# A change to a kernel

A Trainium2 kernel in raw Bass. Each change is traced through the code before it is run; then its result is given, and at the end why.

## The reference

~~~python
import numpy as np
import jax
import jax.numpy as jnp
def _softmax(x, axis=-1):
    return jax.nn.softmax(x, axis=axis)
def _gelu(x):
    return jax.nn.gelu(x, approximate=True)
def _silu(x):
    return jax.nn.silu(x)
def _sigmoid(x):
    return jax.nn.sigmoid(x)
def _layernorm(x, axis=-1, eps=1e-05):
    m = jnp.mean(x, axis=axis, keepdims=True)
    v = jnp.var(x, axis=axis, keepdims=True)
    return (x - m) / jnp.sqrt(v + eps)
def _scatter_add(tgt, idx, src, axis=0):
    return tgt.at[idx].add(src)
def _segment_sum(src, seg, n):
    return jax.ops.segment_sum(src, seg, n)
kernel_name = 'mk_adj_resnorm_d1_adj_r2_cd0312'
def setup_inputs(seed: int=0):
    np.random.seed(seed)
    _w = jnp.asarray
    def _rec_inputs():
        import jax
        import jax.numpy as jnp
        _gk = jax.random.key(seed)
        x = -0.000929 + 1 * jax.random.normal(jax.random.fold_in(_gk, 1), (2048, 256), jnp.float32)
        _a = jax.random.bernoulli(jax.random.fold_in(_gk, 2), 0.00390625, (2048, 2048))
        _af = _a.astype(jnp.float32)
        _af = _af * jax.random.uniform(jax.random.fold_in(_gk, 3), (2048, 2048), jnp.float32, 0.05, 5.22011)
        adj = _af
        return (x, adj)
    x, adj = _rec_inputs()
    def _L0_gnn_setup():
        import jax, jax.numpy as jnp
        import numpy as np
        N = 1024
        HID = 256
        H = 8
        key = jax.random.key(seed)
        ks = jax.random.split(key, 8)
        x = jax.random.normal(ks[0], (N, HID), dtype=jnp.float32)
        sp = jax.random.normal(ks[1], (N, N), dtype=jnp.float32)
        zero_mask = jax.random.uniform(ks[2], (N, N)) < 0.2
        spatial_encoding = jnp.where(zero_mask, 0.0, sp)
        edge_encoding = jax.random.normal(ks[3], (N, N), dtype=jnp.float32)
        s = 1.0 / np.sqrt(HID)
        Wq = jax.random.normal(ks[4], (HID, HID * H), dtype=jnp.float32) * s
        Wk = jax.random.normal(ks[5], (HID, HID * H), dtype=jnp.float32) * s
        Wv = jax.random.normal(ks[6], (HID, HID * H), dtype=jnp.float32) * s
        Wout = jax.random.normal(ks[7], (HID * H, HID), dtype=jnp.float32) * (1.0 / np.sqrt(HID * H))
        return {'x': x, 'spatial_encoding': spatial_encoding, 'edge_encoding': edge_encoding, 'Wq': Wq, 'Wk': Wk, 'Wv': Wv, 'Wout': Wout}
    _L0_gnn_all = _L0_gnn_setup()
    _L0_gnn_in = {k: v for k, v in _L0_gnn_all.items() if k in ('Wq', 'Wk', 'Wv', 'Wout')}
    del _L0_gnn_all
    return {'x': x, 'adj': adj, 'L0_gnn_Wq': _L0_gnn_in['Wq'], 'L0_gnn_Wk': _L0_gnn_in['Wk'], 'L0_gnn_Wv': _L0_gnn_in['Wv'], 'L0_gnn_Wout': _L0_gnn_in['Wout']}
def reference(x, adj, L0_gnn_Wq, L0_gnn_Wk, L0_gnn_Wv, L0_gnn_Wout):
    import jax
    import jax.numpy as jnp
    def _L0_gnn_ref(x, spatial_encoding, edge_encoding, Wq, Wk, Wv, Wout):
        import jax, jax.numpy as jnp
        import numpy as np
        N = 1024
        HID = 256
        H = 8
        n, d = x.shape
        h = Wq.shape[1] // d
        scale = d ** (-0.5)
        q = (x @ Wq).reshape(h, n, d)
        k = (x @ Wk).reshape(h, n, d)
        v = (x @ Wv).reshape(h, n, d)
        a = jnp.einsum('hnd,hmd->hnm', q, k) * scale
        a = a + spatial_encoding + edge_encoding
        mask = spatial_encoding == 0.0
        a = jnp.where(mask, -1000000.0, a)
        a = jax.nn.softmax(a, axis=-1)
        a = jnp.where(mask, 0.0, a)
        out = jnp.einsum('hnm,hmd->hnd', a, v)
        out = out.transpose(1, 0, 2).reshape(n, h * d)
        return out @ Wout
    x = _layernorm(x + _L0_gnn_ref(x, adj, adj, L0_gnn_Wq, L0_gnn_Wk, L0_gnn_Wv, L0_gnn_Wout), axis=-1)
    return x
_drawn_inputs = setup_inputs
def setup_inputs(seed=0):
    import zlib
    import numpy as np
    out = dict(_drawn_inputs(seed))
    spreads = {}
    factors = {}
    for name, (base, spread) in spreads.items():
        noise = np.random.default_rng([zlib.crc32(name.encode()), seed]).standard_normal(out[name].shape)
        drawn = base * np.exp(spread * noise) if base else spread * noise
        out[name] = jnp.asarray(drawn.astype(out[name].dtype))
    for name, factor in factors.items():
        out[name] = (out[name] * factor).astype(out[name].dtype)
    return out
~~~

## The kernel

This version passes the check below. Parts that the changes do not touch are left out, as marked.

~~~python
from contextlib import ExitStack
import concourse.bass as bass
from concourse import mybir
F32 = mybir.dt.float32
F32R = mybir.dt.float32r
U8 = mybir.dt.uint8
ALU = mybir.AluOpType
ACT = mybir.ActivationFunctionType
AX_X = mybir.AxisListType.X
P = 128
BANK = 512
HI, LO = 0, 1
BIG = 2.0 ** 100
FLOOR = -1.0e6
NO_FLOOR = -(2.0 ** 120)
LOWEST = -3.0e38
EPS = 1e-5
QUAD, QUADS = 32, 4
LAG = 3
RING = 6
SLOTS = 5
LO_EVERY = 2
def graph_attention_layernorm(nc, x, adj, wq, wk, wv, wout, out):
    N, D = x.shape
    H = wq.shape[1] // D
    C = N // (N // H)
    R = N // H
    KC = D // P
    HALVES = R // P
    TILES = C * HALVES
    BANKS = N // BANK
    TPB = BANK // P
    CHUNKS = N // P
    ALL = H * TILES
    SCALE = float(D) ** -0.5
    assert C == H and KC == 2 and HALVES == 2 and BANKS == 4 and BANK == KC * R and TILES == 16
    with ExitStack() as ctx:
        def sem(name):
            return ctx.enter_context(nc.semaphore(name))
        def sbuf(name, shape, dt=F32, where=ctx):
            return where.enter_context(nc.sbuf_tensor(name, shape, dt))
        m_dram = nc.dram_tensor("m_dram", [TILES, P, N], F32, kind="Internal").ap()
        y_acc = sbuf("y_acc", [P, TILES, D])
        ident = sbuf("ident", [P, P])
        k_split = sbuf("k_split", [P, 2, KC, N], F32R)
        v_split = sbuf("v_split", [P, CHUNKS, 2, D], F32R)
        q_split = [sbuf(f"q_split{i}", [P, 2, KC, R], F32R) for i in range(2)]
        vt_split = [sbuf(f"vt_split{i}", [P, 2, KC, R], F32R) for i in range(2)]
        before = ExitStack()
        raw_places = []
        for i in range(SLOTS + 1):
            sbuf(f"high_place{i}", [P, KC, D], where=before)
            raw_places.append(sbuf(f"raw_w{i}", [P, KC, D], where=before))
        sbuf("high_place_x", [P, HALVES, D], where=before)
        raw_x = sbuf("raw_x", [P, HALVES, D], where=before)
        raw_slot, raw_wout = raw_places[:SLOTS], raw_places[SLOTS]
        before.close()
        w_slot = [sbuf(f"w_slot{i}", [P, 2, KC, D], F32R) for i in range(SLOTS)]
        w_out = sbuf("w_out", [P, 2, KC, D], F32R)
        x_t = sbuf("x_t", [P, 2, KC, R], F32R)
        m_sb = [sbuf(f"m_sb{i}", [P, N]) for i in range(2)]
        t_p = sbuf("t_p", [P, N])
        blocks = [sbuf(f"blocks{i}", [P, N]) for i in range(2)]
        p_turned = sbuf("p_turned", [P, N])
        p_split = [sbuf(f"p_split{i}", [P, 2, N], F32R) for i in range(2)]
        ONE_PLACE = TILES - 2
        adj_place = [blocks[1][:, i * BANK:(i + 1) * BANK] for i in range(BANKS)]
        def turned_place(tau):
            return blocks[(tau - ONE_PLACE + 1) % 2 if tau >= ONE_PLACE else 0]
        def turned_before(tau):
            return tau - 1 if tau < ONE_PLACE else tau - 2 if tau > ONE_PLACE else None
        by_pool, by_dve = {}, {}
        for a in range(TILES * BANKS):
            t, q = divmod(a, BANKS)
            kind = by_pool if q in ((2,) if t == 0 else (1, 2, 3)) else by_dve
            kind[a] = len(kind) + 1
        def mark_before(a):
            earlier = [e for e in by_pool if e < a and e % BANKS % 2 == a % BANKS % 2]
            return max(earlier) if earlier else None
        zero_mark = [sbuf(f"zero_mark{i}", [P, BANK], U8) for i in range(3)]
        small = sbuf("small", [P, 180])
        taken = [0]
        def part_of_small(n):
            taken[0] += n
            return small[:, taken[0] - n:taken[0]]
        maxima = part_of_small(TILES * (BANKS + 1)).rearrange("p (t b) -> p t b", t=TILES)
        neg_max, row_sum, floor_exp, rdenom, count, no_mask = (part_of_small(TILES) for _ in range(6))
        chunk_count = part_of_small(BANKS)
        ln = sbuf("ln", [P, 144])
        bn = ln[:, 0:6]
        mean_var = ln[:, 8:8 + 2 * TILES].rearrange("p (t s) -> p t s", s=2)
        var_eps, std, rstd, newton, inv = (ln[:, 64 + i * TILES:64 + (i + 1) * TILES] for i in range(5))
        y_bank = [ctx.enter_context(nc.psum_tensor(f"y_bank{i}", [P, BANK], F32)) for i in range(2)]
        bank = [ctx.enter_context(nc.psum_tensor(f"bank{i}", [P, BANK], F32)) for i in range(RING)]
        ident_filled, ident_ready = sem("ident_filled"), sem("ident_ready")
        x_loaded = sem("x_loaded")
        w_loaded = [sem(f"w_loaded{i}") for i in range(SLOTS)]
        w_hi, w_lo = sem("w_hi"), sem("w_lo")
        wout_loaded, wout_hi, wout_lo = sem("wout_loaded"), sem("wout_hi"), sem("wout_lo")
        y_loaded = [sem(f"y_loaded{i}") for i in range(2)]
        projected, proj_hi = sem("projected"), sem("proj_hi")
        scores_done = sem("scores_done")
        emptied = [sem(f"emptied{i}") for i in range(RING)]
        max_ready, exp_done, floor_done = sem("max_ready"), sem("exp_done"), sem("floor_done")
        turned = sem("turned")
        shuffled = [sem(f"shuffled{i}") for i in range(QUADS)]
        p_hi, p_lo = sem("p_hi"), sem("p_lo")
        denom_ready, rdenom_ready = sem("denom_ready"), sem("rdenom_ready")
        y_done, y_half, y_added = sem("y_done"), sem("y_half"), sem("y_added")
        adj_loaded = [sem(f"adj_loaded{i}") for i in range(4)]
        marked, m_scaled, m_by_pool, m_by_dve = sem("marked"), sem("m_scaled"), sem("m_by_pool"), sem("m_by_dve")
        counted, floor_part, floors = sem("counted"), sem("floor_part"), sem("floors")
        m_stored = [sem(f"m_stored{i}") for i in range(2)]
        m_loaded = [sem(f"m_loaded{i}") for i in range(2)]
        bn_ready, mv_ready, ln_var, ln_std = sem("bn_ready"), sem("mv_ready"), sem("ln_var"), sem("ln_std")
        ln_step, normed, stored = sem("ln_step"), sem("normed"), sem("stored")
        adj_rows = adj.rearrange("(f p c) j -> c f p j", f=HALVES, c=C)
        x_pairs = x.rearrange("(f p c) e -> c p f e", f=HALVES, c=C)
        out_tokens = out.rearrange("(f p c) e -> f p c e", f=HALVES, c=C)
        y_tokens = y_acc[:].rearrange("p (c f) e -> p f c e", f=HALVES)
        TERMS = [(a, b, k) for k in range(KC) for a, b in ((HI, HI), (HI, LO), (LO, HI))]
        home, nth, fills = {}, {}, [0] * RING
        def give_home(key):
            r = len(home) % RING
            fills[r] += 1
            home[key] = (r, fills[r])
            if key[0] != "s":
                nth[key] = len(nth)
        w_order = {}
        def in_order(key):
            give_home(key)
            if key[0] in ("k", "q", "vt"):
                w_order[key] = len(w_order)
        LAST_Q = 2 * (C - 2)
        TURN_X = LAST_Q + 1
        FIRST_V = {(0, 3): (("vt", 0), ("vt", 1)), (1, 0): (("v", 0), ("vt", 2)), (1, 1): (("v", 1), ("vt", 3)),
                   (1, 2): (("v", 2), ("vt", 4)), (1, 3): (("v", 3), ("vt", 5)), (2, 0): (("v", 4), ("vt", 6)),
                   (2, 1): (("v", 5), ("vt", 7)), (2, 2): (("v", 6),), (2, 3): (("v", 7),)}
        LATER_V = {(1, 2): (("vt", 0),), (1, 3): (("vt", 1),), (2, 0): (("v", 0), ("vt", 2), ("v", 1), ("vt", 3)),
                   (2, 1): (("v", 2), ("vt", 4)), (2, 2): (("v", 3), ("vt", 5)), (2, 3): (("v", 4), ("vt", 6)),
                   (3, 0): (("v", 5), ("vt", 7)), (3, 1): (("v", 6), ("v", 7))}
        FIRST_K = {(0, 0): (4, 5), (0, 1): (6, 7)}
        NEXT_K = {(TILES - 1, 0): (0,), (TILES - 1, 1): (1, 2), (TILES - 1, 2): (3, 4), (TILES - 1, 3): (5, 6)}
        def due(tau, b):
            h, t = divmod(tau, TILES)
            if h >= H:
                return
            for c in FIRST_K.get((t, b), ()) if h == 0 else ((C - 1,) if (t, b) == (0, 0) else ()):
                yield "k", h, c
            if t % 2 == 0 and t <= LAST_Q and b == (2 if tau == 0 else 1):
                yield "q", h, t // 2 + 1
            for kind, c in (LATER_V if h else FIRST_V).get((t, b), ()):
                yield kind, h, c
            if h + 1 < H:
                if (t, b) == (TURN_X, 3):
# ... lines 156 to 160 left out
        def keys_due(tau):
            return tau % TILES == TILES - 1 and tau < ALL - 1
        START = (("k", 0, 0), ("k", 0, 1), ("q", 0, 0), ("k", 0, 2), ("k", 0, 3))
        in_order(("x", 0))
        for key in START:
            in_order(key)
        for tau in range(ALL):
# ... lines 168 to 172 left out
        W_FROM = {"k": wk, "q": wq, "vt": wv}
        LAST_TILES = ALL - 2
        EARLY_NORM = TILES - 4
        NORM_PARTS = [slice(0, EARLY_NORM), slice(EARLY_NORM, TILES - 2), slice(TILES - 2, TILES)]
        FIRST_NORM = slice(0, 3)
        def q_slot(h, c):
            return q_split[(h * C + c) % 2]
        def halves(bank_ap):
            return bank_ap[:].rearrange("p (o r) -> p o r", o=2)
        def place_of(key, part):
            kind, h = key[0], key[1]
            if kind == "x":
                return x_t[:, part]
            if kind == "k":
                return k_split[:, part, :, key[2] * R:(key[2] + 1) * R]
            if kind == "q":
                return q_slot(h, key[2])[:, part]
            if kind == "vt":
                return vt_split[key[2] % 2][:, part]
            return v_split[:, key[2] * HALVES:(key[2] + 1) * HALVES, part, :]
        def w_of(key):
            return w_slot[w_order[key] % SLOTS]
        def w_columns(n):
            kind, _, c = w_keys[n]
            return W_FROM[kind].rearrange("(k p) n -> p k n", p=P)[:, :, c * D:(c + 1) * D]
        def rows_of(w, h):
            return w[h * R:(h + 1) * R, :].rearrange("(a p) e -> p a e", p=P)
        def quad(i):
            return slice(i * QUAD, (i + 1) * QUAD)
        def m_piece(a):
            t, q = divmod(a, BANKS)
            rows = BANK // C
            return m_sb[t % 2][:].rearrange("p (c r) -> p c r", c=C)[:, :, q * rows:(q + 1) * rows]
        def moved_by_sync(tau):
            return QUADS - 1 if tau < ALL - 1 else QUADS // 2
        def by_chunk(ap):
            return ap.rearrange("p (j i b) -> p j i b", i=QUADS, b=QUAD)
        with nc.Block() as block:
            @block.sync
            def _(sp):
                def load_x(h):
                    if h:
                        sp.wait_ge(projected, nth["q", h - 1, C - 1] + 1)
                    sp.dma_start(raw_x[:], rows_of(x, h)).then_inc(x_loaded, 16)
                def load_w(n):
                    sp.dma_start(raw_slot[n % SLOTS][:], w_columns(n)).then_inc(w_loaded[n % SLOTS], 16)
                def load_wout(h):
                    if h:
                        sp.wait_ge(projected, nth["v", h - 1, C - 1] + 1)
                    sp.dma_start(raw_wout[:], rows_of(wout, h)).then_inc(wout_loaded, 16)
                def m_of(a):
                    if a in by_pool:
                        sp.wait_ge(m_by_pool, by_pool[a])
                    else:
                        sp.wait_ge(m_by_dve, by_dve[a])
                def load_adj(t, q):
                    if t >= TILES:
                        return
                    if t:
                        m_of((t - 1) * BANKS + q)
                    sp.dma_start(adj_place[q], adj_rows[t // 2, t % 2][:, q * BANK:(q + 1) * BANK]
                                 ).then_inc(adj_loaded[q], 16)
                def store_m(t):
                    for a in (t * BANKS, t * BANKS + 2, t * BANKS + 3):
                        m_of(a)
                    if t >= 2:
                        sp.wait_ge(m_stored[t % 2], 16 * (t // 2))
                    sp.dma_start(m_dram[t], m_sb[t % 2][:]).then_inc(m_stored[t % 2], 16)
                def load_y(c):
                    if c >= 2:
                        sp.wait_ge(y_loaded[c % 2], 16 * (c // 2))
                    sp.dma_start(y_acc[:, c * HALVES:(c + 1) * HALVES], x_pairs[c]).then_inc(y_loaded[c % 2], 16)
                def shuffle(tau, i):
                    if i == 0:
                        sp.wait_ge(turned, tau + 1)
                    if tau:
                        sp.wait_ge(p_lo, 4 * (tau - 1) + i + 1)
                    for j in range(moved_by_sync(tau)):
                        sp.dma_start(p_turned[quad(j), i * BANK:(i + 1) * BANK],
                                     turned_place(tau)[quad(i), j * BANK:(j + 1) * BANK]).then_inc(shuffled[i], 16)
                load_x(0)
                load_w(1)
# ... lines 255 to 281 left out
                def store_out(first, stop):
                    for f in range(HALVES):
                        sp.dma_start(out_tokens[f][:, first:stop], y_tokens[:, f, first:stop]).then_inc(stored, 16)
# ... lines 285 to 293 left out
            def _(pe):
                def own(key):
                    r, fill = home[key]
                    if fill > 1:
                        pe.wait_ge(emptied[r], fill - 1)
                    return bank[r]
                def wait_emptied(key):
                    r, fill = home[key]
                    pe.wait_ge(emptied[r], fill)
                def project(key, left, right):
                    dst = own(key)
                    for o in range(2):
                        for i, (a, b, k) in enumerate(TERMS):
                            mm = nc.tensor.matmul(dst[:, o * R:(o + 1) * R], left[:, a, k, o * P:(o + 1) * P],
                                                  right[:, b, k, :], start=(i == 0), stop=(i == len(TERMS) - 1))
                    mm.then_inc(projected, 1)
                def project_x(key):
                    wait_emptied(("x", key[1]))
                    pe.wait_ge(w_lo, w_order[key] + 1)
                    project(key, w_of(key), x_t)
                def project_v(key):
                    kind, h, c = key
                    pe.wait_ge(wout_lo, h + 1)
                    wait_emptied(("vt", h, c))
                    project(key, vt_split[c % 2], w_out)
                def turn_x(h):
                    dst = own(("x", h))
                    pe.wait_ge(x_loaded, 16 * (h + 1))
                    for kc in range(KC):
                        for f in range(HALVES):
                            mm = nc.tensor.transpose(dst[:, kc * R + f * P:kc * R + (f + 1) * P],
                                                     raw_x[:, f, kc * P:(kc + 1) * P], ident[:])
                    mm.then_inc(projected, 1)
                def scores(tau, b):
# ... lines 328 to 336 left out
                    for i, (a, kk, k) in enumerate(TERMS):
                        mm = nc.tensor.matmul(dst[:], q[:, a, k, f * P:(f + 1) * P],
                                              k_split[:, kk, k, b * BANK:(b + 1) * BANK],
                                              start=(i == 0), stop=(i == len(TERMS) - 1))
                    mm.then_inc(scores_done, 1)
                def values_hi(tau, g):
# ... lines 343 to 354 left out
                def values_lo(tau, first, last):
                    y = y_bank[tau % 2]
                    if first == 0:
                        pe.wait_ge(p_lo, 4 * (tau + 1))
                    for j in range(TPB * first, TPB * (last + 1)):
                        mm = nc.tensor.matmul(y[:, 0:D], p_split[tau % 2][:, LO, j * P:(j + 1) * P],
                                              v_split[:, j, HI], start=False, stop=(j == CHUNKS - 1))
                    if last == BANKS - 1:
                        mm.then_inc(y_done, 1)
                def values(tau, g):
                    values_hi(tau, g)
                    if tau % TILES == TILES - 1 and tau < ALL - 1:
                        values_lo(tau, g, g)
                    elif g % LO_EVERY == LO_EVERY - 1:
                        values_lo(tau, g + 1 - LO_EVERY, g)
# ... lines 370 to 373 left out
                for tau in range(ALL + LAG):
                    for g in range(BANKS):
# ... lines 376 to 379 left out
                        for key in due(tau, g):
                            if key[0] == "x":
                                turn_x(key[1])
                            elif key[0] == "v":
                                project_v(key)
                            else:
                                project_x(key)
                    if LAST_TILES <= tau < ALL:
                        for g in range(BANKS):
                            values(tau - LAG, g)
            @block.gpsimd
            def _(pool):
                nc.gpsimd.memset(t_p[:, 0:P], 1.0).then_inc(ident_filled, 1)
                pool.wait_ge(ident_filled, 1)
                nc.gpsimd.affine_select(out=ident[:], in_=t_p[:, 0:P], compare_op=ALU.is_equal, fill=0.0, base=0,
                                        pattern=[[-1, P]], channel_multiplier=1).then_inc(ident_ready, 1)
                split = [0]
                def lo_w(upto):
                    while split[0] < min(upto, len(w_keys)):
                        n = split[0]
                        split[0] = n + 1
                        w = w_slot[n % SLOTS]
                        pool.wait_ge(w_hi, n + 1)
                        nc.gpsimd.tensor_tensor(w[:, LO], raw_slot[n % SLOTS][:], w[:, HI].bitcast(F32),
                                                ALU.subtract).then_inc(w_lo, 1)
                def lo_wout(h):
                    pool.wait_ge(wout_hi, h + 1)
                    nc.gpsimd.tensor_tensor(w_out[:, LO], raw_wout[:], w_out[:, HI].bitcast(F32),
                                            ALU.subtract).then_inc(wout_lo, 1)
                def lo_p(tau, i):
                    hi, lo = (by_chunk(p_split[tau % 2][:, part])[:, :, i, :] for part in (HI, LO))
                    pool.wait_ge(p_hi, 4 * tau + i + 1)
                    nc.gpsimd.tensor_tensor(lo, p_turned[:, i * BANK:(i + 1) * BANK].rearrange(
                        "p (j b) -> p j b", b=QUAD), hi.bitcast(F32), ALU.subtract).then_inc(p_lo, 1)
                def add_adj(t, q):
                    a = t * BANKS + q
                    pool.wait_ge(m_scaled, by_pool[a])
                    nc.gpsimd.tensor_tensor(m_piece(a), m_piece(a), adj_place[q].rearrange("p (r c) -> p c r", c=C),
                                            ALU.add).then_inc(m_by_pool, 1)
                lo_w(3)
                for key in START:
                    lo_w(w_order[key] + 4)
                    if key == START[2]:
                        add_adj(0, 2)
                for tau in range(ALL + LAG):
                    t = tau % TILES
                    for b in range(BANKS):
                        if keys_due(tau) and b < 2:
                            for key in due(tau, b):
                                lo_w(w_order[key] + 3)
                        if 2 <= tau < ALL + 2 and b < 2:
                            lo_p(tau - 2, 2 * b)
                            if tau < ALL + 1:
                                lo_p(tau - 2, 2 * b + 1)
                        if tau + 1 < TILES and b:
                            add_adj(t + 1, b)
                        for key in due(tau, b):
                            if key in w_order:
                                lo_w(w_order[key] + 3)
                        if t == 0 and tau < ALL and b == (1 if tau == 0 else BANKS - 1):
                            lo_wout(tau // TILES)
            @block.scalar
            def _(act):
                split = [0]
                def hi_w(upto):
                    while split[0] < min(upto, len(w_keys)):
                        n = split[0]
                        split[0] = n + 1
                        w = w_slot[n % SLOTS]
                        act.wait_ge(w_loaded[n % SLOTS], 16 * (n // SLOTS + 1))
                        nc.scalar.activation(w[:, HI], raw_slot[n % SLOTS][:], ACT.Copy).then_inc(w_hi, 1)
                def load_w(n):
                    if n < len(w_keys):
                        if n >= SLOTS:
                            act.wait_ge(projected, nth[w_keys[n - SLOTS]] + 1)
                        act.dma_start(raw_slot[n % SLOTS][:], w_columns(n)).then_inc(w_loaded[n % SLOTS], 16)
                def hi_wout(h):
                    act.wait_ge(wout_loaded, 16 * (h + 1))
                    nc.scalar.activation(w_out[:, HI], raw_wout[:], ACT.Copy).then_inc(wout_hi, 1)
                def hi_of(key):
                    act.wait_ge(projected, nth[key] + 1)
                    nc.scalar.activation(place_of(key, HI), halves(bank[home[key][0]]), ACT.Copy,
                                         scale=SCALE / 2 if key[0] == "q" else 1.0).then_inc(proj_hi, 1)
                def exp_tile(tau):
                    t = tau % TILES
                    act.wait_ge(max_ready, tau + 1)
                    nc.scalar.activation(t_p[:], t_p[:], ACT.Exp, bias=neg_max[:, t:t + 1], scale=1.0,
                                         accum_out=row_sum[:, t:t + 1]).then_inc(exp_done, 1)
                    nc.scalar.activation(floor_exp[:, t:t + 1], maxima[:, t, BANKS:BANKS + 1], ACT.Exp,
                                         bias=neg_max[:, t:t + 1], scale=1.0).then_inc(floor_done, 1)
                def hi_p(tau, i):
                    if i == 0 and tau >= 2:
                        act.wait_ge(y_done, tau - 1)
                    act.wait_ge(shuffled[i], 64 * (tau + 1))
                    nc.scalar.activation(by_chunk(p_split[tau % 2][:, HI])[:, :, i, :],
                                         p_turned[:, i * BANK:(i + 1) * BANK].rearrange("p (j b) -> p j b", b=QUAD),
                                         ACT.Copy).then_inc(p_hi, 1)
                def sqrt_of(part, tiles):
                    act.wait_ge(ln_var, part + 1)
                    nc.scalar.activation(std[:, tiles], var_eps[:, tiles], ACT.Sqrt).then_inc(ln_std, 1)
                def load_m(tau):
                    if tau < TILES + 2:
                        act.wait_ge(m_stored[tau % 2], 16 * TILES // 2)
                    act.dma_start(m_sb[tau % 2][:], m_dram[tau % TILES]).then_inc(m_loaded[tau % 2], 16)
                def scale_mark(t, q):
                    a = t * BANKS + q
                    if t >= 2:
                        act.wait_ge(m_stored[t % 2], 16 * (t // 2))
                        act.wait_ge(max_ready, t - 1)
                    act.wait_ge(marked, a + 1)
                    nc.scalar.activation(m_piece(a), zero_mark[q % 2][:].rearrange("p (r c) -> p c r", c=C), ACT.Copy,
                                         scale=-BIG).then_inc(m_scaled, 1)
                def shuffle(tau, i):
                    if i == 0:
                        act.wait_ge(turned, tau + 1)
                    if tau:
                        act.wait_ge(p_lo, 4 * (tau - 1) + i + 1)
                    for j in range(moved_by_sync(tau), QUADS):
                        act.dma_start(p_turned[quad(j), i * BANK:(i + 1) * BANK],
                                      turned_place(tau)[quad(i), j * BANK:(j + 1) * BANK]).then_inc(shuffled[i], 16)
                def projected_of(tau, b):
                    for key in due(tau, b):
                        hi_of(key)
                        if key in w_order:
                            load_w(w_order[key] + SLOTS)
                            hi_w(w_order[key] + 3)
                load_w(0)
                hi_w(1)
                hi_of(("x", 0))
                hi_w(3)
                for key in START:
                    hi_of(key)
                    load_w(w_order[key] + SLOTS)
                    hi_w(w_order[key] + 4)
                    if key == START[2]:
                        scale_mark(0, 2)
                for tau in range(ALL + LAG):
                    h, t = divmod(tau, TILES)
                    if 1 <= tau <= ALL:
                        exp_tile(tau - 1)
                    if TILES <= tau + 1 < ALL:
                        load_m(tau + 1)
                    for b in range(BANKS):
                        if keys_due(tau) and b < 2:
                            projected_of(tau, b)
                        if 2 <= tau < ALL + 2 and b < 2:
                            hi_p(tau - 2, 2 * b)
                            hi_p(tau - 2, 2 * b + 1)
                        if tau + 1 < TILES and b:
                            scale_mark(t + 1, b)
                        if not (keys_due(tau) and b < 2):
                            projected_of(tau, b)
                        if tau == ALL and b == 1:
                            sqrt_of(0, NORM_PARTS[0])
                        if 1 <= tau <= ALL and b == 2:
                            for i in range(QUADS):
                                shuffle(tau - 1, i)
                        if t == 0 and tau < ALL and b == (1 if tau == 0 else BANKS - 1):
                            hi_wout(h)
                sqrt_of(1, NORM_PARTS[1])
                sqrt_of(2, NORM_PARTS[2])
            @block.vector
            def _(dve):
                def lo_of(key):
                    r = home[key][0]
                    dve.wait_ge(proj_hi, nth[key] + 1)
                    hi = place_of(key, HI).bitcast(F32)
                    if key[0] == "q":
                        nc.vector.scalar_tensor_tensor(out=place_of(key, LO), in0=halves(bank[r]), scalar=SCALE / 2,
                                                       in1=hi, op0=ALU.mult, op1=ALU.subtract
                                                       ).then_inc(emptied[r], 1)
                    else:
                        nc.vector.tensor_tensor(place_of(key, LO), halves(bank[r]), hi, ALU.subtract
                                                ).then_inc(emptied[r], 1)
                def score(tau, b):
                    r, t = home["s", tau, b][0], tau % TILES
                    dve.wait_ge(scores_done, BANKS * tau + b + 1)
                    if b == 0 and tau >= TILES:
                        dve.wait_ge(m_loaded[tau % 2], 16 * (tau // 2 - TILES // 2 + 1))
                    if b == 0 and tau:
                        dve.wait_ge(turned, tau)
                    if tau < TILES and b == 0:
                        dve.wait_ge(m_by_pool, max(n for a, n in by_pool.items() if a // BANKS == tau))
                        dve.wait_ge(m_by_dve, max(n for a, n in by_dve.items() if a // BANKS == tau))
                    nc.vector.tensor_tensor_reduce(out=t_p[:, b * BANK:(b + 1) * BANK], in0=bank[r][:],
                                                   in1=m_sb[tau % 2][:, b * BANK:(b + 1) * BANK], scale=2.0,
                                                   scalar=LOWEST, op0=ALU.add, op1=ALU.max,
                                                   accum_out=maxima[:, t, b:b + 1]).then_inc(emptied[r], 1)
                def row_max(tau):
                    t = tau % TILES
                    for b in range(BANKS):
                        r, fill = home["s", tau, b]
                        dve.wait_ge(emptied[r], fill)
                    if tau < TILES:
                        dve.wait_ge(floors, tau + 1)
                    nc.vector.tensor_reduce(neg_max[:, t:t + 1], maxima[:, t], AX_X, ALU.max,
                                            negate=True).then_inc(max_ready, 1)
                def turn(tau):
                    if tau and turned_before(tau) is not None:
                        for i in range(QUADS):
                            dve.wait_ge(shuffled[i], 64 * (turned_before(tau) + 1))
                    elif tau:
                        dve.wait_ge(m_by_pool, len(by_pool))
                        dve.wait_ge(m_by_dve, len(by_dve))
                    dve.wait_ge(exp_done, tau + 1)
                    nc.vector.transpose(turned_place(tau)[:].rearrange("p (q j b) -> p j q b", q=QUADS, b=QUAD),
                                        t_p[:].rearrange("p (j q b) -> p j q b", q=QUADS, b=QUAD)
                                        ).then_inc(turned, 1)
                def denominator(tau):
                    t = tau % TILES
                    dve.wait_ge(floor_done, tau + 1)
                    nc.vector.tensor_scalar(row_sum[:, t:t + 1], floor_exp[:, t:t + 1], count[:, t:t + 1],
                                            row_sum[:, t:t + 1], ALU.mult, ALU.add).then_inc(denom_ready, 1)
                    dve.wait_ge(denom_ready, tau + 1)
                    nc.vector.reciprocal(rdenom[:, t:t + 1], row_sum[:, t:t + 1]).then_inc(rdenom_ready, 1)
                def add_y(tau):
                    t = tau % TILES
                    y = y_acc[:, t, :]
                    if tau < TILES and t % HALVES == 0:
                        dve.wait_ge(y_loaded[t // HALVES % 2], 16 * (t // HALVES // 2 + 1))
                    dve.wait_ge(rdenom_ready, tau + 1)
                    dve.wait_ge(y_done, tau + 1)
                    nc.vector.scalar_tensor_tensor(out=y, in0=y_bank[tau % 2][:, 0:D], scalar=rdenom[:, t:t + 1], in1=y,
                                                   op0=ALU.mult, op1=ALU.add).then_inc(y_half, 1)
                    dve.wait_ge(y_half, tau + 1)
                    nc.vector.scalar_tensor_tensor(out=y, in0=y_bank[tau % 2][:, D:2 * D], scalar=rdenom[:, t:t + 1],
                                                   in1=y, op0=ALU.mult, op1=ALU.add).then_inc(y_added, 1)
                def build(t, q):
                    a = t * BANKS + q
                    mark = zero_mark[q % 2 if a in by_pool else 2]
                    dve.wait_ge(adj_loaded[q], 16 * (t + 1))
                    if t:
                        dve.wait_ge(counted, t)
                    if a in by_pool and mark_before(a) is not None:
                        dve.wait_ge(m_scaled, by_pool[mark_before(a)])
                    if a in by_dve and by_dve[a] > 1:
                        dve.wait_ge(m_by_dve, by_dve[a] - 1)
                    nc.vector.tensor_scalar(mark[:], adj_place[q], 0.0, None, ALU.is_equal, ALU.add,
                                            accum_out=chunk_count[:, q:q + 1]).then_inc(marked, 1)
                    if a in by_dve:
                        if t >= 2:
                            dve.wait_ge(m_stored[t % 2], 16 * (t // 2))
                        dve.wait_ge(marked, a + 1)
                        nc.vector.scalar_tensor_tensor(
                            out=m_piece(a), in0=mark[:].rearrange("p (r c) -> p c r", c=C), scalar=-BIG,
                            in1=adj_place[q].rearrange("p (r c) -> p c r", c=C),
                            op0=ALU.mult, op1=ALU.add).then_inc(m_by_dve, 1)
                    if q == BANKS - 1:
                        dve.wait_ge(marked, a + 1)
                        nc.vector.tensor_reduce(count[:, t:t + 1], chunk_count, AX_X, ALU.add).then_inc(counted, 1)
                        dve.wait_ge(counted, t + 1)
                        nc.vector.tensor_scalar(no_mask[:, t:t + 1], count[:, t:t + 1], 0.0, NO_FLOOR,
                                                ALU.is_equal, ALU.mult).then_inc(floor_part, 1)
                        dve.wait_ge(floor_part, t + 1)
                        nc.vector.tensor_scalar(maxima[:, t, BANKS:BANKS + 1], no_mask[:, t:t + 1], FLOOR, None,
                                                ALU.add).then_inc(floors, 1)
                def moments(t):
                    dve.wait_ge(y_added, (H - 1) * TILES + t + 1)
                    if t:
                        dve.wait_ge(mv_ready, t)
                    nc.vector.bn_stats(bn, y_acc[:, t, :]).then_inc(bn_ready, 1)
                    dve.wait_ge(bn_ready, t + 1)
                    nc.vector.bn_aggr(mean_var[:, t, :], bn).then_inc(mv_ready, 1)
                def all_vars(part, tiles):
                    dve.wait_ge(mv_ready, tiles.stop)
                    nc.vector.tensor_scalar(var_eps[:, tiles], mean_var[:, tiles, 1], EPS, None,
                                            ALU.add).then_inc(ln_var, 1)
                def inverse_std(part, tiles):
                    dve.wait_ge(ln_std, part + 1)
                    nc.vector.reciprocal(rstd[:, tiles], std[:, tiles]).then_inc(ln_step, 1)
                    dve.wait_ge(ln_step, 5 * part + 1)
                    nc.vector.tensor_tensor(newton[:, tiles], rstd[:, tiles], rstd[:, tiles],
                                            ALU.mult).then_inc(ln_step, 1)
                    dve.wait_ge(ln_step, 5 * part + 2)
                    nc.vector.tensor_tensor(inv[:, tiles], newton[:, tiles], var_eps[:, tiles],
                                            ALU.mult).then_inc(ln_step, 1)
                    dve.wait_ge(ln_step, 5 * part + 3)
                    nc.vector.tensor_scalar(newton[:, tiles], inv[:, tiles], -0.5, 1.5, ALU.mult,
                                            ALU.add).then_inc(ln_step, 1)
                    dve.wait_ge(ln_step, 5 * part + 4)
                    nc.vector.tensor_tensor(inv[:, tiles], newton[:, tiles], rstd[:, tiles],
                                            ALU.mult).then_inc(ln_step, 1)
                    dve.wait_ge(ln_step, 5 * part + 5)
                def normalise(tiles):
                    for t in range(tiles.start, tiles.stop):
                        nc.vector.tensor_scalar(y_acc[:, t, :], y_acc[:, t, :], mean_var[:, t, 0:1], inv[:, t:t + 1],
                                                ALU.subtract, ALU.mult).then_inc(normed, 1)
                def lo_p(tau, i):
                    hi, lo = (by_chunk(p_split[tau % 2][:, part])[:, :, i, :] for part in (HI, LO))
                    dve.wait_ge(p_hi, 4 * tau + i + 1)
                    nc.vector.tensor_tensor(lo, p_turned[:, i * BANK:(i + 1) * BANK].rearrange(
                        "p (j b) -> p j b", b=QUAD), hi.bitcast(F32), ALU.subtract).then_inc(p_lo, 1)
                lo_of(("x", 0))
                for q in range(BANKS):
# ... lines 674 to 715 left out
_INS = ["x", "adj", "L0_gnn_Wq", "L0_gnn_Wk", "L0_gnn_Wv", "L0_gnn_Wout"]
def kernel(**inputs):
# ... lines 718 to 722 left out
    for name in _INS:
        a = _np.ascontiguousarray(inputs[name])
        arrays[f"in_{name}_dram"] = a
        args.append(nc.dram_tensor(f"in_{name}_dram", a.shape, mybir.dt.from_np(a.dtype), kind="ExternalInput").ap())
    args.append(nc.dram_tensor("out_0_dram", inputs["x"].shape, F32, kind="ExternalOutput").ap())
# ... lines 728 to 731 left out
~~~

## The check

Each version is built for the chip and then run in the instruction-level simulator with its race detector on. The run must end, and the outputs must be finite and agree with the reference within bounds. A version can fail by a data race, a semaphore race, a deadlock, NaN or inf, wrong values, a read of memory that it has not written, or a refusal by the build. The simulator fills memory that was never written with NaN and refuses most reads of bytes that still belong to an earlier tile. The race detector takes semaphore waits and drains, with what follows from them, as order. Queue order serves between TensorE's matmuls and transposes, except in the row-tile case below; on another engine it does not order a compute instruction's write after an earlier compute instruction's read, whatever the distance. It also counts as data races, when nothing orders them, two engines on one PSUM bank and 32-partition quadrant, reads included; two matmuls from different row tiles of one tiling mode into one bank and quadrant; and two Pool instructions in which different Q7 cores both read or both write the same 16 partitions, the cores being counted from each operand's start partition. A wait on an engine's compute instruction covers its earlier compute instructions. Most reads of SBUF or PSUM bytes last written under another tensor's name are refused, padding included.

## Change 1, to the kernel above

~~~diff
--- before.py
+++ after.py
@@ -13,6 +13,7 @@
 BIG = 2.0 ** 100
 FLOOR = -1.0e6
 NO_FLOOR = -(2.0 ** 120)
+LEAST_NORMAL = 2.0 ** -126
 LOWEST = -3.0e38
 EPS = 1e-5
 QUAD, QUADS = 32, 4
@@ -69,16 +70,25 @@
             return blocks[(tau - ONE_PLACE + 1) % 2 if tau >= ONE_PLACE else 0]
         def turned_before(tau):
             return tau - 1 if tau < ONE_PLACE else tau - 2 if tau > ONE_PLACE else None
+        small = sbuf("small", [P, 180])
+        ACT_MARKS = (1, 2)
+        big_count = small[:, 176:176 + len(ACT_MARKS)]
+        def marked_by_act(a):
+            return a // BANKS > 0 and a % BANKS in ACT_MARKS
         by_pool, by_dve = {}, {}
         for a in range(TILES * BANKS):
             t, q = divmod(a, BANKS)
             kind = by_pool if q in ((2,) if t == 0 else (1, 2, 3)) else by_dve
             kind[a] = len(kind) + 1
+        nth_mark, nth_absolute = {}, {}
+        for a in range(TILES * BANKS):
+            kind = nth_absolute if marked_by_act(a) else nth_mark
+            kind[a] = len(kind) + 1
         def mark_before(a):
-            earlier = [e for e in by_pool if e < a and e % BANKS % 2 == a % BANKS % 2]
+            earlier = [e for e in by_pool if e < a and not marked_by_act(e) and e % BANKS % 2 == a % BANKS % 2]
             return max(earlier) if earlier else None
         zero_mark = [sbuf(f"zero_mark{i}", [P, BANK], U8) for i in range(3)]
-        small = sbuf("small", [P, 180])
+        nonzero = sbuf("nonzero", [P, BANK], U8)
         taken = [0]
         def part_of_small(n):
             taken[0] += n
@@ -86,6 +96,7 @@
         maxima = part_of_small(TILES * (BANKS + 1)).rearrange("p (t b) -> p t b", t=TILES)
         neg_max, row_sum, floor_exp, rdenom, count, no_mask = (part_of_small(TILES) for _ in range(6))
         chunk_count = part_of_small(BANKS)
+        big = sbuf("big", [P, 1])
         ln = sbuf("ln", [P, 144])
         bn = ln[:, 0:6]
         mean_var = ln[:, 8:8 + 2 * TILES].rearrange("p (t s) -> p t s", s=2)
@@ -108,6 +119,8 @@
         denom_ready, rdenom_ready = sem("denom_ready"), sem("rdenom_ready")
         y_done, y_half, y_added = sem("y_done"), sem("y_half"), sem("y_added")
         adj_loaded = [sem(f"adj_loaded{i}") for i in range(4)]
+        big_filled = sem("big_filled")
+        absolute, unscaled = sem("absolute"), sem("unscaled")
         marked, m_scaled, m_by_pool, m_by_dve = sem("marked"), sem("m_scaled"), sem("m_by_pool"), sem("m_by_dve")
         counted, floor_part, floors = sem("counted"), sem("floor_part"), sem("floors")
         m_stored = [sem(f"m_stored{i}") for i in range(2)]
@@ -389,6 +402,7 @@
                             values(tau - LAG, g)
             @block.gpsimd
             def _(pool):
+                nc.gpsimd.memset(big[:], BIG).then_inc(big_filled, 1)
                 nc.gpsimd.memset(t_p[:, 0:P], 1.0).then_inc(ident_filled, 1)
                 pool.wait_ge(ident_filled, 1)
                 nc.gpsimd.affine_select(out=ident[:], in_=t_p[:, 0:P], compare_op=ALU.is_equal, fill=0.0, base=0,
@@ -414,8 +428,11 @@
                 def add_adj(t, q):
                     a = t * BANKS + q
                     pool.wait_ge(m_scaled, by_pool[a])
-                    nc.gpsimd.tensor_tensor(m_piece(a), m_piece(a), adj_place[q].rearrange("p (r c) -> p c r", c=C),
-                                            ALU.add).then_inc(m_by_pool, 1)
+                    adj_piece = adj_place[q].rearrange("p (r c) -> p c r", c=C)
+                    if marked_by_act(a):
+                        nc.gpsimd.tensor_tensor(m_piece(a), adj_piece, m_piece(a), ALU.subtract).then_inc(m_by_pool, 1)
+                    else:
+                        nc.gpsimd.tensor_tensor(m_piece(a), m_piece(a), adj_piece, ALU.add).then_inc(m_by_pool, 1)
                 lo_w(3)
                 for key in START:
                     lo_w(w_order[key] + 4)
@@ -486,9 +503,25 @@
                     if t >= 2:
                         act.wait_ge(m_stored[t % 2], 16 * (t // 2))
                         act.wait_ge(max_ready, t - 1)
-                    act.wait_ge(marked, a + 1)
+                    act.wait_ge(marked, nth_mark[a])
                     nc.scalar.activation(m_piece(a), zero_mark[q % 2][:].rearrange("p (r c) -> p c r", c=C), ACT.Copy,
                                          scale=-BIG).then_inc(m_scaled, 1)
+                def mark_zeros(t, q):
+                    a = t * BANKS + q
+                    if t >= 2:
+                        act.wait_ge(m_stored[t % 2], 16 * (t // 2))
+                        act.wait_ge(max_ready, t - 1)
+                    act.wait_ge(adj_loaded[q], 16 * (t + 1))
+                    if nth_absolute[a] > 1:
+                        act.wait_ge(m_scaled, by_pool[max(e for e in nth_absolute if e < a)])
+                        act.wait_ge(counted, t)
+                    nc.scalar.activation(nonzero[:], adj_place[q], ACT.Abs, scale=1.0 / LEAST_NORMAL
+                                         ).then_inc(absolute, 1)
+                    act.wait_ge(absolute, nth_absolute[a])
+                    nc.scalar.activation(m_piece(a), nonzero[:].rearrange("p (r c) -> p c r", c=C), ACT.Relu,
+                                         scale=-BIG, bias=big[:],
+                                         accum_out=big_count[:, ACT_MARKS.index(q):ACT_MARKS.index(q) + 1]
+                                         ).then_inc(m_scaled, 1)
                 def shuffle(tau, i):
                     if i == 0:
                         act.wait_ge(turned, tau + 1)
@@ -503,6 +536,7 @@
                         if key in w_order:
                             load_w(w_order[key] + SLOTS)
                             hi_w(w_order[key] + 3)
+                act.wait_ge(big_filled, 1)
                 load_w(0)
                 hi_w(1)
                 hi_of(("x", 0))
@@ -525,7 +559,10 @@
                         if 2 <= tau < ALL + 2 and b < 2:
                             hi_p(tau - 2, 2 * b)
                             hi_p(tau - 2, 2 * b + 1)
-                        if tau + 1 < TILES and b:
+                        if tau + 1 < TILES and b == 1:
+                            for q in ACT_MARKS:
+                                mark_zeros(t + 1, q)
+                        if tau + 1 < TILES and b and b not in ACT_MARKS:
                             scale_mark(t + 1, b)
                         if not (keys_due(tau) and b < 2):
                             projected_of(tau, b)
@@ -604,8 +641,28 @@
                     dve.wait_ge(y_half, tau + 1)
                     nc.vector.scalar_tensor_tensor(out=y, in0=y_bank[tau % 2][:, D:2 * D], scalar=rdenom[:, t:t + 1],
                                                    in1=y, op0=ALU.mult, op1=ALU.add).then_inc(y_added, 1)
+                def sum_counts(t):
+                    dve.wait_ge(marked, max(n for e, n in nth_mark.items() if e // BANKS == t))
+                    nc.vector.tensor_reduce(count[:, t:t + 1], chunk_count, AX_X, ALU.add).then_inc(counted, 1)
+                    dve.wait_ge(counted, t + 1)
+                    nc.vector.tensor_scalar(no_mask[:, t:t + 1], count[:, t:t + 1], 0.0, NO_FLOOR,
+                                            ALU.is_equal, ALU.mult).then_inc(floor_part, 1)
+                    dve.wait_ge(floor_part, t + 1)
+                    nc.vector.tensor_scalar(maxima[:, t, BANKS:BANKS + 1], no_mask[:, t:t + 1], FLOOR, None,
+                                            ALU.add).then_inc(floors, 1)
                 def build(t, q):
                     a = t * BANKS + q
+                    if marked_by_act(a):
+                        if q == max(ACT_MARKS):
+                            dve.wait_ge(m_scaled, by_pool[a])
+                            if t:
+                                dve.wait_ge(counted, t)
+                            nc.vector.tensor_scalar(chunk_count[:, ACT_MARKS[0]:ACT_MARKS[-1] + 1], big_count,
+                                                    1.0 / BIG, None, ALU.mult).then_inc(unscaled, 1)
+                            dve.wait_ge(unscaled, t)
+                        if q == BANKS - 1:
+                            sum_counts(t)
+                        return
                     mark = zero_mark[q % 2 if a in by_pool else 2]
                     dve.wait_ge(adj_loaded[q], 16 * (t + 1))
                     if t:
@@ -619,20 +676,13 @@
                     if a in by_dve:
                         if t >= 2:
                             dve.wait_ge(m_stored[t % 2], 16 * (t // 2))
-                        dve.wait_ge(marked, a + 1)
+                        dve.wait_ge(marked, nth_mark[a])
                         nc.vector.scalar_tensor_tensor(
                             out=m_piece(a), in0=mark[:].rearrange("p (r c) -> p c r", c=C), scalar=-BIG,
                             in1=adj_place[q].rearrange("p (r c) -> p c r", c=C),
                             op0=ALU.mult, op1=ALU.add).then_inc(m_by_dve, 1)
                     if q == BANKS - 1:
-                        dve.wait_ge(marked, a + 1)
-                        nc.vector.tensor_reduce(count[:, t:t + 1], chunk_count, AX_X, ALU.add).then_inc(counted, 1)
-                        dve.wait_ge(counted, t + 1)
-                        nc.vector.tensor_scalar(no_mask[:, t:t + 1], count[:, t:t + 1], 0.0, NO_FLOOR,
-                                                ALU.is_equal, ALU.mult).then_inc(floor_part, 1)
-                        dve.wait_ge(floor_part, t + 1)
-                        nc.vector.tensor_scalar(maxima[:, t, BANKS:BANKS + 1], no_mask[:, t:t + 1], FLOOR, None,
-                                                ALU.add).then_inc(floors, 1)
+                        sum_counts(t)
                 def moments(t):
                     dve.wait_ge(y_added, (H - 1) * TILES + t + 1)
                     if t:
~~~

### Trace

1. Hunks in order.
   - `LEAST_NORMAL` is added.
   - `small` moves up; `big_count = small[:, 176:178]`, `marked_by_act`, `nth_mark` and `nth_absolute` are new; `mark_before` skips ACT pieces; U8 tile `nonzero` is new.
   - `big` [P,1] is new.
   - Semaphores `big_filled`, `absolute`, `unscaled` are new.
   - Pool fills `big`; `add_adj` becomes adj − piece for ACT pieces.
   - ACT: `scale_mark` waits on `nth_mark`; `mark_zeros` is new; `big_filled` is awaited; the b == 1 trip marks q = 1 and 2.
   - DVE: `sum_counts` is split out; `build` rescales `big_count` into `chunk_count[:, 1:3]` for ACT pieces.

2. Space, in bytes per partition. y_acc 16384, ident 512, k_split 32768, v_split 32768, q_split 8192, vt_split 8192, the raw/weight region 28672, m_sb 16384, t_p 8192, blocks 16384, p_turned 8192, p_split 32768: together 209408. zero_mark adds 1536, small 720, ln 576: 212240. New are nonzero 512 and big 4: 212756. Rounding small and big to 32 bytes gives 212800. The Trainium skill puts the usable size at 224 − 16 = 208 KiB, which is 212992. It fits, with little over.

3. Operands. `activation` on SBUF with a [P,1] bias, an immediate scale and an accumulator is a form ScalarE takes; the Pool `tensor_tensor` has SBUF operands only. `big` is written by Pool, and ACT awaits `big_filled` before everything else. Both are legal and initialised.

4. Arithmetic of the mark. Does `Abs` with scale 2^126 keep zero apart from nonzero? 0 gives 0; 0.05 × 2^126 is far above 255; above 4 the fp32 product is inf. The result goes to a U8 tile, so the intent rests on saturation. The Trainium skill does not say how such a value converts, so this stays a residual doubt. With saturation, `Relu(-BIG * 255 + BIG)` is 0, and a zero entry gives BIG; adj − BIG then matches the old −BIG + adj. The sign is consistent.

5. Semaphore counts. `by_pool`: a=2 is 1; a=5, 6, 7 are 2, 3, 4; the last, a=63, is 46. ACT issues (t,1), (t,2) at b = 1 and (t,3) at b = 3, so `m_scaled` rises in that order. `nth_mark`: tile 0 holds 1..4, tile 1 has a=4 as 5 and a=7 as 6, tile 15 ends at 34; `marked` is raised only in non-ACT builds. `nth_absolute`: a=5 is 1, a=6 is 2, a=62 is 30. `unscaled` rises once per tile from t = 1, and `dve.wait_ge(unscaled, t)` matches. Counts agree for the first, middle and last tiles.

6. Reuse of `nonzero`. Does the second `Abs` overwrite it before the first `Relu` has read? For a=6, `act.wait_ge(m_scaled, by_pool[max(e for e in nth_absolute if e < a)])` waits for by_pool[5] = 2, which is that Relu's own increment. Closed for every later piece as well.

7. Reuse of m_sb. `mark_zeros` keeps the `m_stored[t % 2]` and `max_ready` waits for t >= 2, as `scale_mark` did, and adj_place is read after `adj_loaded[q]` reaches 16(t+1). The Sync reload of that quarter waits on `m_of`, and Pool's add follows `m_scaled`, which follows the Abs. That closes too.

8. Where is `big_count`? `part_of_small` hands out 16 × 5 = 80 columns to `maxima`, then 6 × 16 = 96, so `taken` is 176. `chunk_count = part_of_small(BANKS)` is then columns 176..179. `big_count` is `small[:, 176:178]`. The two overlap: `big_count[:, 0]` is `chunk_count[:, 0]`, and `big_count[:, 1]` is `chunk_count[:, 1]`. Columns 176..179 fill the 180-wide tile, so nothing is spare.

9. Who writes column 176 for tile t >= 1? DVE's `build(t, 0)` does, by `accum_out=chunk_count[:, q:q + 1]` with q = 0, and ACT's `mark_zeros(t, 1)` does, by `accum_out=big_count[:, 0:1]`. What orders them? DVE waits for `adj_loaded[0]`, `counted >= t` and its own `m_by_dve`; none follows ACT's write. ACT waits for `m_stored`, `max_ready >= t - 1`, `adj_loaded[1]`, the previous `m_scaled` and `counted >= t`. `counted >= t` comes from `sum_counts(t-1)`, which `build(t, 0)` itself awaits, so it lies before both. `adj_loaded[1]` at 16(t+1) follows the Pool or DVE add of tile t−1. No `marked` wait stands in `mark_zeros`.

10. Can an indirect wait order them? At tau = t−1 ACT has already awaited `max_ready >= tau` in `exp_tile(tau - 1)`, tile t−2's row maximum, and `projected` and `shuffled` counts. `projected` goes through PE's `own`, which awaits banks emptied six homes earlier, and `shuffled` belongs to tile tau−2. The DVE main loop is left out, so the place of `build(t, 0)` among these is unseen; a chain in some tile is possible, but the printed waits show none, and all fifteen tiles t = 1..15 would need one. In the other direction, DVE waits for `m_scaled` only at q = 2, after `build(t, 0)`.

11. A further pair: for a=5, `nth_absolute` is 1, so `counted` is not awaited at all. ACT's write of column 176 in tile 1 then has no printed order after `sum_counts(0)`, whose reduction reads columns 176..179; `adj_loaded[1] >= 32` follows only tile 0's q = 1 build. Hidden START interleaving could order this one.

12. Values, should the overlap go undetected. If ACT writes last, column 176 holds BIG × n and the count is enormous. `floor_exp` is exp(−1e6 − max), 0 for a normal row, so count times it is still 0, and the `count == 0` test reads false, as it should where zeros exist. A fully masked row has y = 0 anyway, and 2^109 stays finite. So the wrong count hardly reaches the output; the unordered writes are the visible fault.

13. Weighing. The first fault met is ACT's and DVE's writes of `small` column 176 within one tile, with no ordering wait printed, repeated over fifteen tiles. The U8 saturation is a smaller doubt, and deadlock shows no printed sign. The forecast is a data race reported by the detector.

Verdict before the run: it fails with a data race (chance of passing: 6 in 100).

### Result

The version produced NaN or inf.

~~~text
NonfiniteError: dt.float32@blocks1_set+512:[[2048, 128], [1, 512]]_scaled_and_biased has 73 nonfinite elements, 0.11138916015625%
~~~

## Trying a fix

The message names 512 columns of `blocks1` from column 512. That is `adj_place[1]`, read by `mark_zeros` through `ACT.Abs` with `scale=1.0 / LEAST_NORMAL`. Entries of `adj` reach 5.22011, and 4 times 2^126 is 2^128, past fp32; 73 of 65536 elements is the printed 0.11138916015625%. Step 4 saw the inf but relied on U8 saturation, while the scaled value itself is refused. The new scale set this off. A repair must keep every scaled value finite. Taking `Abs` unscaled into the fp32 `m_piece(a)` and scaling by -2^124 in `Relu` does so without a U8 conversion. Steps 8 and 9 also found `big_count` on the columns of `chunk_count`; it needs columns of its own.

~~~diff
--- before.py
+++ after.py
@@ -71,7 +71,7 @@
         def turned_before(tau):
             return tau - 1 if tau < ONE_PLACE else tau - 2 if tau > ONE_PLACE else None
-        small = sbuf("small", [P, 180])
+        small = sbuf("small", [P, 182])
         ACT_MARKS = (1, 2)
-        big_count = small[:, 176:176 + len(ACT_MARKS)]
+        big_count = small[:, 180:180 + len(ACT_MARKS)]
         def marked_by_act(a):
             return a // BANKS > 0 and a % BANKS in ACT_MARKS
@@ -89,5 +89,4 @@
             return max(earlier) if earlier else None
         zero_mark = [sbuf(f"zero_mark{i}", [P, BANK], U8) for i in range(3)]
-        nonzero = sbuf("nonzero", [P, BANK], U8)
         taken = [0]
         def part_of_small(n):
@@ -516,9 +515,9 @@
                         act.wait_ge(m_scaled, by_pool[max(e for e in nth_absolute if e < a)])
                         act.wait_ge(counted, t)
-                    nc.scalar.activation(nonzero[:], adj_place[q], ACT.Abs, scale=1.0 / LEAST_NORMAL
-                                         ).then_inc(absolute, 1)
+                    nc.scalar.activation(m_piece(a), adj_place[q].rearrange("p (r c) -> p c r", c=C), ACT.Abs,
+                                         scale=1.0).then_inc(absolute, 1)
                     act.wait_ge(absolute, nth_absolute[a])
-                    nc.scalar.activation(m_piece(a), nonzero[:].rearrange("p (r c) -> p c r", c=C), ACT.Relu,
-                                         scale=-BIG, bias=big[:],
+                    nc.scalar.activation(m_piece(a), m_piece(a), ACT.Relu,
+                                         scale=-0.25 / LEAST_NORMAL, bias=big[:],
                                          accum_out=big_count[:, ACT_MARKS.index(q):ACT_MARKS.index(q) + 1]
                                          ).then_inc(m_scaled, 1)
~~~

5.22011 times 2^124 stays below 2^127. Every entry of at least 0.05 gives 0 after `Relu`, and a zero gives exactly `BIG`. The `absolute` wait orders the in-place pass, and the `m_stored` and `max_ready` waits cover the earlier use. The `counted` wait protects `big_count` from tile 2 on. Dropping `nonzero` frees 512 bytes and `small` grows by 8. The remaining risk is an order that rests on left-out lines of the Vector or Sync queue. Chance of passing: 80 in 100.

The patched version passed the check.

The run confirms that the patched version passes; it was not run on a chip. The patch cures the overflow without added order. It gives up the U8 mark and part of the exactness: an entry above zero and below 2^-24 now leaves part of `BIG` after `Relu`, though the drawn entries start at 0.05. The separate columns for `big_count` close the overlap on paper, but no run tested that hunk alone.

## Why change 1 failed

An ACTIVATE applies its scale before the function, in fp32, as the Trainium skill's page on ScalarE states, and the check refuses a nonfinite intermediate even where a narrower store would clip it. Before the change VectorE made the mark with `ALU.is_equal`, and ScalarE scaled only that mark by `-BIG`, which stays finite. On a chip +∞ after the affine takes the function's special result, so the outcome there is unclear.

The trace in hindsight. Step 4 met the cause and let it go, although the check lists NaN or inf among the failures and not only for the outputs. Setting the product beside the upper bound in `setup_inputs` would have shown that an `Abs` overflows on these inputs. Step 13 then called the U8 doubt "smaller", which misplaced the failure that the inputs made certain.

Steps 8 and 9 recount the shared columns correctly. That fault is likely real, but no run reported it: the first `Abs` precedes the first `Relu`, which is the first writer of `big_count`. The patched version moves `big_count` to columns 180 and 181.

Step 10 is wrong that DVE waits for `m_scaled` only at q = 2. From t = 2 `build(t, 3)` waits for it too, through `mark_before`, but for tile t−1's q = 3 piece, so that wait does not order `build(t, 0)` against ACT's write in tile t either.

To carry over. When a change scales a ScalarE input by a large constant, multiply the scale by the input of largest magnitude that can reach it and add the bias: the fp32 value must stay finite, whatever the output type would clip.
